# A change to a kernel

A Trainium2 kernel in raw Bass. Each change is traced through the code before it is run; then its result is given, and at the end why.

## The inputs

From the reference program:

~~~python
kernel_name = 'mk_gnn_resnorm_d2_gnn_r8_b22fe6'
~~~

The reference program's inputs, by name, type and shape:

~~~text
x: float32 [6250, 128]
src: int32 [200000]
dst: int32 [200000]
edge_attr_128: float32 [200000, 128]
L0_gnn_global_feats: float32 [256, 64]
L0_gnn_W: float32 [128, 320]
L1_gnn_W1: float32 [128, 128]
L1_gnn_b1: float32 [128]
L1_gnn_g1: float32 [128]
L1_gnn_bt1: float32 [128]
L1_gnn_We1: float32 [256, 128]
L1_gnn_be1: float32 [128]
L1_gnn_We2: float32 [128, 1]
L1_gnn_be2: float32 [1]
L1_gnn_Wn1: float32 [128, 128]
L1_gnn_bn1: float32 [128]
L1_gnn_Wn2: float32 [128, 1]
L1_gnn_bn2: float32 [1]
L1_gnn_Wg: float32 [256, 128]
L1_gnn_bg: float32 [128]
L1_gnn_g2: float32 [128]
L1_gnn_bt2: float32 [128]
~~~

## The kernel

This version passes the check below. Parts that the changes do not touch are left out, as marked.

~~~python
from contextlib import ExitStack
import concourse.bass as bass
from concourse import mybir
F32 = mybir.dt.float32
BF16 = mybir.dt.bfloat16
I32 = mybir.dt.int32
ALU = mybir.AluOpType
ACT = mybir.ActivationFunctionType
AX = mybir.AxisListType
DVE = mybir.EngineType.DVE
SP = mybir.EngineType.SP
P = 128
J = 4
CHUNK = P * J
W0 = 64
W = 40
PARTS = 3
# ... lines 18 to 22 left out
def gnn_pair(nc, n_nodes, n_edges, io):
    n_chunks = -(-n_edges // CHUNK)
    last_start = n_edges - CHUNK
    repeated = (n_chunks * CHUNK - n_edges) // J
    n_blocks = -(-n_nodes // P)
# ... lines 28 to 32 left out
    n_pairs = -(-n_chunks // 2)
    GB = 4
    n_groups = -(-n_blocks // GB)
    blocks_of = [min(GB, n_blocks - GB * g) for g in range(n_groups)]
# ... lines 37 to 42 left out
    with ctx:
        def sb(name, shape, dt=F32):
            return ctx.enter_context(nc.sbuf_tensor(name, shape, dt))
# ... lines 46 to 49 left out
        sums = sb("sums", [P, 2, columns])
        aggr = sums[:, 0, :]
        x_rows = sb("x_rows", [P, n_blocks, P])
        gathered = x_rows[:, :, :].rearrange("p b f -> p (b f)")[:, 0:G_SLOTS * J * 2 * P] \
            .rearrange("p (s j f) -> p s j f", s=G_SLOTS, j=J)
        x1_rows = sb("x1_rows", [P, n_blocks, P])
        h_cols = sb("h_cols", [P, padded])
        ring = sb("ring", [P, 21 * BANK])
        edge_ring = ring[:, 0:V_SLOTS * SUPER * J * P].rearrange("p (s c j f) -> p s c j f", s=V_SLOTS, c=SUPER, j=J)
        x1_flat = x1_rows[:, :, :].rearrange("p b f -> p (b f)")
        early = [0]
        def early_temp(cols):
            early[0] += cols
            assert early[0] <= n_blocks * P
            return x1_flat[:, early[0] - cols:early[0]]
# ... lines 65 to 77 left out
        widest = sb("widest", [1, 2])
        widest_i = sb("widest_i", [1, 1], I32)
        ident = sb("ident", [P, P])
        ident_b = sb("ident_b", [P, P], BF16)
        ones = sb("ones", [P, P])
        ones_b = sb("ones_b", [P, P], BF16)
        iota_i = sb("iota_i", [P, WP], I32)
        iota1_i = sb("iota1_i", [P, W0], I32)
        iota1 = sb("iota1", [P, W0])
        eps = sb("eps", [P, 1])
        w_node = sb("w_node", [P, P])
# ... lines 89 to 95 stand in the diff
        wg_h = sb("wg_h", [P, P])
        wg_a = sb("wg_a", [P, P])
# ... lines 98 to 107 stand in the diff
        pair_rows = sb("pair_rows", [P, 2, P])
        onehot3 = sb("onehot3", [P, 3, J, WP], BF16)
        onehot3_t = sb("onehot3_t", [WP, 2, J, P], BF16)
# ... lines 111 to 119 left out
        stats = sb("stats", [P, 2, GB, 6])
        moments = sb("moments", [P, 2, GB, 2])
        rstd = sb("rstd", [P, 2, GB])
# ... lines 123 to 128 stand in the diff
            at[0] += cols * depth
            a = a if dt == F32 else a.bitcast(dt)
            return a.rearrange("p (s c) -> p s c", s=depth)
        GC = GB * P
        pre = temp(GC)
        soft = temp(GC)
        y1 = temp(GC)
# ... lines 136 to 141 stand in the diff
        const_bank = bank[7]
        iota3_p = const_bank[:, 0:WP]
        iota1_p = const_bank[:, 128:128 + W]
        count_out = const_bank[:, 256:256 + n_blocks]
        names = {}
        def done(name):
            if name not in names:
                names[name] = sem("s_" + name)
            return names[name]
        def need(eng, name, n):
            if n >= 0:
                eng.wait_ge(done(name), n + 1)
        def loaded(eng, name, n=1):
            eng.wait_ge(done(name), 16 * n)
        def slot_uses(k, slots):
            return (n_groups - k + slots - 1) // slots
        def whole_blocks(g):
            return blocks_of[g] - (1 if g == n_groups - 1 and tail_nodes else 0)
        def out_dmas(k, end):
            return sum((whole_blocks(g) > 0) + (whole_blocks(g) < blocks_of[g]) for g in range(k, end, 2))
        def block_cols(g):
            return slice(g * GC, g * GC + blocks_of[g] * P)
# ... lines 164 to 182 left out
        XW_EVERY = 8
        def edge_sums(eng, out, values, hot):
            for j in range(J):
                last = eng.matmul(out, hot[:, j, :], values[:, j, :], start=(j == 0), stop=(j == J - 1), skip_group_check=True)
            return last
        def edge_counts(eng, out, hot):
            half = hot.bitcast(BF16).rearrange("p j (w t) -> p j w t", t=2)
            for j in range(J):
                last = eng.matmul(out, ones_b[:, :], half[:, j, :, 1], start=(j == 0), stop=(j == J - 1), skip_group_check=True)
# ... lines 192 to 198 left out
        def turn_onehot3(eng, out, hot):
            for j in range(J):
                last = eng.transpose(out[:, j, :], hot[:, j, :], ident_b[:, :])
            return last
        def dst_part(eng, out, hot_t, win):
            for j in range(J):
                last = eng.matmul(out[:, j, :], hot_t[:, j, :], win, start=True, stop=True, skip_group_check=True)
# ... lines 206 to 208 left out
        def edge_dots(eng, out, hid):
            for j in range(J):
                last = eng.scalar_tensor_tensor(hid[:, j, :], hid[:, j, :], 0.0, wide["we2"][:, :], ALU.max,
                                                ALU.mult, accum_out=out[:, j:j + 1])
            return last
        def weigh(eng, out, dst, wt):
            for j in range(J):
                last = eng.tensor_scalar(out[:, j, :], iota1_p, dst[:, j:j + 1], wt[:, j:j + 1], ALU.is_equal, ALU.mult)
            return last
        def weighted_sums(eng, out, rows_, hot):
            for j in range(J):
                last = eng.matmul(out, rows_[:, j, P:2 * P], hot[:, j, :], start=(j == 0), stop=(j == J - 1))
            return last
        def add_window(eng, table, start, width, part):
            return eng.tensor_tensor(table[..., bass.ds(start, width)], table[..., bass.ds(start, width)], part, ALU.add)
        def load_starts(table, c, engine):
            n = min(REGS, n_chunks - c)
            top = n_nodes - 1 if table is not start3_row else PARTS * (n_nodes - 1)
# ... lines 227 to 230 left out
        def further_windows(eng, layer, body):
            width = (W0, W)[layer]
            need(eng, "widest", 0)
# ... lines 234 to 245 left out
        def w1_bank(g):
            return bank[2 + 4 * (g % 2)]
        def turned(c):
            return bank[c % 2][0:WP, 0:J * P // 2].bitcast(BF16).rearrange("w (j e) -> w j e", j=J)
        def hidden(c):
            return bank[2 + c % 2][:, :].rearrange("p (j f) -> p j f", j=J)
        def window_out(c):
            return bank[4 + c % 2][:, 0:W]
        def pair_sums_of(c):
# ... lines 255 to 262 stand in the diff
            for g in range(row_groups):
                n = min(P, n_chunks - g * P)
                eng.dma_start(chunk_dst[0:n, g, :], io["dst_by_chunk"][g * P:g * P + n, :]).then_inc(done("chunk_dst"), 16)
# ... lines 266 to 278 left out
            need(eng, "pair_mm", n_pairs - 1)
            need(eng, "edge_row", 0)
            further_windows(eng, 0, far_edges)
            for g in range(n_groups):
                nb = blocks_of[g]
# ... lines 284 to 287 left out
                need(eng, "part2", g)
                eng.dma_start(dst_table[g * GC * PARTS:(g * GC + nb * P) * PARTS, :].rearrange("(b p s) f -> p b (s f)", p=P, s=PARTS),
                              dst_out[:, g % 2, 0:nb * PARTS * P].rearrange("p (b f) -> p b f", b=nb)).then_inc(done(f"dst_table{g % 2}"), 16)
            need(eng, "pad_rows", 0)
            eng.dma_start(dst_table[padded * PARTS:dst_rows * PARTS, :], pad_rows[:, :]).then_inc(done("dst_table_pad"), 16)
            loaded(eng, "dst_table_pad")
            for k in range(2):
                loaded(eng, f"dst_table{k}", slot_uses(k, 2))
# ... lines 296 to 319 left out
        def _(eng):
            eng.memset(ident[:, :], 0.0).then_inc(done("blank"), 1)
# ... lines 322 to 330 left out
            for m in (ident, ident_b):
                last = eng.affine_select(out=m[:, :], in_=m[:, :], compare_op=ALU.not_equal, fill=1.0, base=0,
                                         pattern=[[-1, P]], channel_multiplier=1)
            last.then_inc(done("constants"), 1)
# ... lines 335 to 340 left out
            eng.memset(sums[:, 1, :], 0.0).then_inc(done("zeroed"), 1)
            loaded(eng, "x_rows", 2 if tail_nodes else 1)
            eng.tensor_scalar(x_rows[:, :, :], x_rows[:, :, :], LN2, None, ALU.subtract).then_inc(done("x_less"), 1)
            need(eng, "x_less", 0)
            def residual(g):
                nb = blocks_of[g]
                need(eng, "soft_sum", g)
                y = y1[:, g % 2, 0:nb * P]
                xr = x_rows[:, g * GB:g * GB + nb, :].rearrange("p b f -> p (b f)")
                eng.tensor_tensor(y, y, xr, ALU.add).then_inc(done("res"), 1)
            def gain(g):
                nb = blocks_of[g]
                need(eng, "norm2", g)
                z = z1[:, g % 2, 0:nb * P].rearrange("p (b f) -> p b f", b=nb)
                eng.tensor_tensor(z, z, wide["g1"][:, :].unsqueeze(1).to_broadcast([P, nb, P]), ALU.mult).then_inc(done("gain"), 1)
                need(eng, "gain", g)
                eng.tensor_tensor(z, z, wide["bt1"][:, :].unsqueeze(1).to_broadcast([P, nb, P]), ALU.add).then_inc(done("offset"), 1)
            loaded(eng, "small", N_SMALL)
            run_stages(n_groups, [(2, residual), (NORM2_AT, gain)])
            loaded(eng, "lane_src")
            for k in range(min(SRC_SLOTS, n_groups)):
                loaded(eng, f"src_table{k}", slot_uses(k, SRC_SLOTS))
            need(eng, "res", n_groups - 1)
# ... lines 364 to 369 left out
            def far_gather(item, c, start, first):
                eng.wait_ge(done("far_src"), item)
                eng.tensor_tensor(far_token[:, :], far_src[:, :], far_src[:, :], ALU.add).then_inc(done("far_token"), 1)
                for j in range(J):
                    eng.indirect_dma_start(gathered[:, 0, j, :], None, src_table,
# ... lines 375 to 388 stand in the diff
                eng.dma_start(dst, src).then_inc(done("small"), 16)
            small = [
                (w_node[:, :], io["L0_W_t"][0:P, :]), (w_edge[:, :], io["L0_W_t"][P:2 * P, :]),
                (w_glob[:, :], io["L0_W_t"][2 * P:2 * P + 64, :]),
                (glob_col[:, :], io["L0_gnn_global_feats"][0:1, :].rearrange("a k -> k a")),
# ... lines 394 to 398 left out
                (bias[:, 0, :], io["L1_gnn_b1"].rearrange("(a k) -> a k", a=1).partition_broadcast(PARTS)),
                (bias[:, 1, :], io["L1_gnn_be1"].rearrange("(a k) -> a k", a=1).partition_broadcast(PARTS)),
                (wide["g1"][:, :], io["L1_gnn_g1"].rearrange("(a k) -> a k", a=1).partition_broadcast(P)),
                (wide["bt1"][:, :], io["L1_gnn_bt1"].rearrange("(a k) -> a k", a=1).partition_broadcast(P)),
                (wide["we2"][:, :], io["L1_gnn_We2"].rearrange("k a -> a k").partition_broadcast(P)),
                (wide["g2"][:, :], io["L1_gnn_g2"].rearrange("(a k) -> a k", a=1).partition_broadcast(P)),
                (wide["bt2"][:, :], io["L1_gnn_bt2"].rearrange("(a k) -> a k", a=1).partition_broadcast(P)),
            ]
            assert len(small) == N_SMALL
            for dst, src in small:
                load(dst, src)
            need(eng, "zeroed", 0)
            eng.dma_start(h_cols[:, 0:n_nodes], io["x_t"]).then_inc(done("x_cols"), 16)
            eng.dma_start(x_rows[:, 0:full_blocks, :], io["x"][0:full_blocks * P, :].rearrange("(b p) f -> p b f", p=P)).then_inc(done("x_rows"), 16)
            if tail_nodes:
                eng.dma_start(x_rows[0:tail_nodes, full_blocks, :], io["x"][full_blocks * P:n_nodes, :]).then_inc(done("x_rows"), 16)
            eng.dma_start(lane_src[:, :], io["src_by_lane"]).then_inc(done("lane_src"), 16)
            eng.preload_act_table_set("natural_log_exp_and_others")
            def xw_out(g):
                nb = blocks_of[g]
                need(eng, "xw_mm", g)
                eng.activation(x1_rows[:, g * GB:g * GB + nb, :].rearrange("p b f -> p (b f)"),
                               bank[4 + g % 2][:, 0:nb * P], ACT.Copy).then_inc(done("xw"), 1)
            for q in range(n_pairs):
                need(eng, "pair_mm", q)
                need(eng, "pair_turn", q - 2)
                r = pair_nodes(q)
                eng.activation(pair_rows[0:r, q % 2, :], bank[q % 2][0:r, 0:P], ACT.Copy).then_inc(done("pair_rows"), 1)
                if q and q % XW_EVERY == 0 and q // XW_EVERY <= n_groups:
                    xw_out(q // XW_EVERY - 1)
            for g in range(min((n_pairs - 1) // XW_EVERY, n_groups), n_groups):
                xw_out(g)
            def far_rows(item, c, start, first):
                eng.wait_ge(done("far_mm"), item)
                eng.activation(pair_rows[0:W0, 0, :], pair_sums_of(0), ACT.Copy).then_inc(done("far_rows"), 1)
            need(eng, "pair_turn", n_pairs - 1)
            further_windows(eng, 0, far_rows)
            def softplus(g):
                n = blocks_of[g] * P
                t = soft[:, g % 2, 0:n]
                need(eng, "pre", g)
                need(eng, "soft_sum", g - 2)
                eng.activation(t, pre[:, g % 2, 0:n], ACT.Abs).then_inc(done("act"), 1)
                eng.wait_ge(done("act"), 2 * g + 1)
                eng.activation(t, t, ACT.Exp, scale=-1.0).then_inc(done("act"), 1)
                eng.wait_ge(done("act"), 2 * g + 2)
                eng.activation(t, t, ACT.Ln, bias=1.0).then_inc(done("softlog"), 1)
            def inverse_std(g, ready, out, mom, name, freed):
                nb = blocks_of[g]
                need(eng, ready, g)
                need(eng, freed, g - 2)
                o = out[:, g % 2, 0:nb]
# ... lines 451 to 456 stand in the diff
                need(eng, "w1_mm", g - 2)
                eng.activation(x1_cols[:, g % 2, 0:n], bank[1][:, 0:n], ACT.Copy).then_inc(done("x1_cols"), 1)
            def relu(g):
                nb = blocks_of[g]
                need(eng, "offset", g)
                if g >= SRC_SLOTS:
                    loaded(eng, f"src_table{g % SRC_SLOTS}", g // SRC_SLOTS)
                o = src_out[:, g % SRC_SLOTS, 0:nb * 2 * P].rearrange("p (b f) -> p b f", b=nb)[:, :, P:2 * P]
                eng.activation(o, z1[:, g % 2, 0:nb * P].rearrange("p (b f) -> p b f", b=nb), ACT.Relu).then_inc(done("relu"), 1)
            def h_turned(g):
                n = blocks_of[g] * P
                need(eng, "h_turn", g)
                if g == 0:
                    need(eng, "xw_mm", n_groups - 1)
                eng.activation(h_cols[:, block_cols(g)], bank[3][:, 0:n], ACT.Copy).then_inc(done("h_cols"), 1)
            def src_rows(g):
                nb = blocks_of[g]
                need(eng, "src_mm", g)
                if g >= SRC_SLOTS:
                    loaded(eng, f"src_table{g % SRC_SLOTS}", g // SRC_SLOTS)
                o = src_out[:, g % SRC_SLOTS, 0:nb * 2 * P].rearrange("p (b f) -> p b f", b=nb)[:, :, 0:P]
                eng.activation(o, bank[4][:, 0:nb * P].rearrange("p (b f) -> p b f", b=nb), ACT.Copy).then_inc(done("src_rows"), 1)
            def part(g, k):
                return dst_out[:, g % 2, 0:blocks_of[g] * PARTS * P].rearrange("p (b s f) -> p b s f", s=PARTS, f=P)[:, :, k, :]
            def part0(g):
                nb = blocks_of[g]
                need(eng, "dst_mm", g)
                if g >= 2:
                    loaded(eng, f"dst_table{g % 2}", g // 2)
                eng.activation(part(g, 0), bank[5][:, 0:nb * P].rearrange("p (b f) -> p b f", b=nb), ACT.Copy).then_inc(done("part0"), 1)
            def part1(g):
                nb = blocks_of[g]
# ... lines 489 to 495 stand in the diff
            def hot_turned(c):
                need(eng, "hot_turn", c)
                need(eng, "hidden", c - 2)
                eng.activation(onehot3_t[:, c % 2, :, :], turned(c), ACT.Copy).then_inc(done("hot_t"), 1)
            def edge_weight(c):
                need(eng, "logit", c)
                need(eng, "weigh", c - 4)
                eng.activation(weight[:, c % 4, :], logit[:, c % 4, :], ACT.Sigmoid, bias=be2_all[:, 0:1]).then_inc(done("weight"), 1)
            run_stages(n_chunks, [(1, hot_turned), (3, edge_weight)])
            def far(item, c, start, first):
                eng.wait_ge(done("far_turn"), item)
                eng.activation(onehot3_t[:, 0, :, :], turned(0), ACT.Copy).then_inc(done("far_hot_t"), 1)
# ... lines 508 to 522 stand in the diff
            for g in range(row_groups):
                n = min(P, n_chunks - g * P)
                for k in range(2):
# ... lines 526 to 543 stand in the diff
                s = 2 * q // SUPER
                if 2 * q % SUPER == 0:
                    eng.wait_ge(edge_in[s % V_SLOTS], super_ready[s])
                need(eng, "hot", q)
# ... lines 548 to 561 stand in the diff
            for g in range(min(n_pairs // XW_EVERY, n_groups), n_groups):
                xw(g)
            def far_sums(item, c, start, first):
                eng.wait_ge(done("far_edges"), item * 16)
                eng.wait_ge(done("far_hot"), item)
# ... lines 567 to 581 stand in the diff
                    if turn:
                        last = eng.transpose(o, lhs(b), ident[:, :])
                    else:
                        last = eng.matmul(o, lhs(b), rhs, start=True, stop=added is None)
                        if added is not None:
                            last = eng.matmul(o, ones_b[0:PARTS, :], bias_parts[:, added, :], start=False, stop=True)
# ... lines 588 to 593 stand in the diff
                need(eng, "x1_cols", g - 1)
                per_block(g, bank[1], lambda b: x1_rows[:, g * GB + b, :], None, turn=True).then_inc(done("x1_turn"), 1)
            def w1_mm(g):
                need(eng, "x1_cols", g)
                need(eng, "norm2", g - 2)
                per_block(g, w1_bank(g), lambda b: x1_cols[:, g % 2, b * P:(b + 1) * P], w1[:, :], added=0).then_inc(done("w1_mm"), 1)
            def h_turn(g):
                need(eng, "relu", g)
                need(eng, "h_cols", g - 1)
                per_block(g, bank[3], lambda b: src_out[:, g % SRC_SLOTS, b * 2 * P + P:(b + 1) * 2 * P], None, turn=True).then_inc(done("h_turn"), 1)
            def table_mm(g):
                cols = lambda b: h_cols[:, (g * GB + b) * P:(g * GB + b + 1) * P]
                need(eng, "h_cols", g)
                need(eng, "src_rows", g - 1)
                per_block(g, bank[4], cols, we1_src[:, :]).then_inc(done("src_mm"), 1)
                need(eng, "rest", g - 1)
                per_block(g, bank[5], cols, we1_dst[:, :], added=1).then_inc(done("dst_mm"), 1)
            run_stages(n_groups, [(4, x1_turn), (5, w1_mm), (0, mean_mm), (NORM2_AT + 2, table_mm), (NORM2_AT + 1, h_turn)])
            need(eng, "rest", n_groups - 1)
            need(eng, "src_rows", n_groups - 1)
# ... lines 614 to 626 left out
            run_stages(n_chunks, [(0, hot_turn), (2, hidden_mm), (5, wsum)])
            def far(item, c, start, first):
# ... lines 629 to 631 left out
                eng.wait_ge(done("far_window"), item * 16)
                dst_part(eng, hidden(0), onehot3_t[:, 0, :, :], window[:, 0, :]).then_inc(done("far_hidden"), 1)
                eng.wait_ge(done("far_weigh"), item)
# ... lines 635 to 649 stand in the diff
            made = [0]
            def step(ins):
                made[0] += 1
                ins.then_inc(own, 1)
                eng.wait_ge(own, made[0])
            need(eng, "blank", 2)
            step(eng.tensor_copy(iota1[:, :], iota1_i[:, :]))
            eng.tensor_copy(iota3_p, iota_i[:, :])
            step(eng.tensor_copy(iota1_p, iota1_i[:, 0:W]))
            loaded(eng, "chunk_dst", row_groups)
            for g in range(row_groups):
                n = min(P, n_chunks - g * P)
                for k, op in enumerate((ALU.min, ALU.max)):
                    last = eng.tensor_reduce(extent[0:n, g, k:k + 1], chunk_dst[0:n, g, :], AX.X, op)
            last.then_inc(done("extent"), 1)
            need(eng, "extent", 0)
            need(eng, "constants", 0)
            for g in range(row_groups):
                n = min(P, n_chunks - g * P)
                for k in range(2):
                    if g:
                        eng.wait_ge(done("extent_mm"), 2 * (g - 1) + k + 1)
                    eng.tensor_scalar(diag[0:n, k, 0:n], ident[0:n, 0:n], extent[0:n, g, k:k + 1], None, ALU.mult).then_inc(done("diag"), 1)
            eng.wait_ge(done("extent_mm"), 2 * row_groups)
            low, high = bank[4][:, 0:n_chunks], bank[5][:, 0:n_chunks]
            eng.tensor_copy(starts[:, 0:n_chunks], low)
            eng.tensor_copy(start_row[0:1, 0:n_chunks], low[0:1, :])
            eng.tensor_scalar(start3_row[0:1, 0:n_chunks], low[32:33, :], float(PARTS), None, ALU.mult)
            step(eng.tensor_scalar(end_row[0:1, 0:n_chunks], high[64:65, :], 1.0, None, ALU.add))
            step(eng.tensor_tensor(reach[0:1, 0:n_chunks], high[0:1, :], starts[0:1, 0:n_chunks], ALU.subtract))
            step(eng.tensor_reduce(widest[0:1, 0:1], reach[0:1, 0:n_chunks], AX.X, ALU.max))
            eng.tensor_copy(widest_i[0:1, 0:1], widest[0:1, 0:1]).then_inc(done("widest"), 1)
            need(eng, "widest", 0)
            loaded(eng, "lane_dst_i")
            step(eng.tensor_copy(lane_dst[:, :, :], lane_dst_i[:, :, :]))
            step(eng.tensor_tensor(lane_dst[:, :, :], lane_dst[:, :, :],
                                   starts[:, 0:n_chunks].unsqueeze(2).to_broadcast([P, n_chunks, J]), ALU.subtract))
# ... lines 687 to 693 stand in the diff
            step(eng.tensor_tensor(bias_b[:, 2, :, :], bias_rest[:, :, :], bias_b[:, 1, :, :], ALU.subtract))
            step(eng.tensor_scalar(bias_parts[:, :, :], bias_b[:, 0, :, :], ident[0:PARTS, 0:1], None, ALU.mult))
            for k in range(1, PARTS):
                step(eng.scalar_tensor_tensor(bias_parts[:, :, :], bias_b[:, k, :, :], ident[0:PARTS, k:k + 1],
                                              bias_parts[:, :, :], ALU.mult, ALU.add))
            eng.sem_inc(done("bias_parts"), 1)
            need(eng, "zeroed", 0)
            regs = None
            def hot(q):
                need(eng, "pair_mm", q - 2)
                for c in range(2 * q, min(2 * q + 2, n_chunks)):
                    last = make_onehot(eng, onehot[:, c % 4, :, :], lane_dst[:, c, :])
                last.then_inc(done("hot"), 1)
            def acc(q):
                nonlocal regs
                need(eng, "pair_turn", q)
                for c in range(2 * q, min(2 * q + 2, n_chunks)):
                    if c % REGS == 0:
# ... lines 712 to 718 stand in the diff
                eng.drain()
                eng.tensor_scalar(shift[:, :], shift[:, :], float(width), None, ALU.add)
                eng.drain()
                eng.tensor_scalar(dst_out_, lane_dst[:, bass.ds(c, 1), :].rearrange("p a j -> p (a j)"), shift[:, 0:1], None, ALU.subtract)
                eng.drain()
            def far_sums(item, c, start, first):
                far_item(item, c, start, first, W0, far_dst[:, :])
                make_onehot(eng, onehot[:, 0, :, :], far_dst[:, :]).then_inc(done("far_hot"), 1)
                eng.wait_ge(done("far_turn0"), item)
                add_window(eng, sums[:, :, :], start, W0, pair_out(0)[:, :, 0, :]).then_inc(done("far_acc"), 1)
                eng.wait_ge(done("far_acc"), item + 1)
            need(eng, "acc", n_chunks - 1)
# ... lines 731 to 740 stand in the diff
                for b in range(blocks_of[g]):
                    k = g * GB + b
                    last = eng.scalar_tensor_tensor(pre[:, g % 2, b * P:(b + 1) * P], bank[0][:, b * P:(b + 1) * P],
                                                    inv_count[:, k:k + 1], x1_rows[:, k, :], ALU.mult, ALU.add)
                last.then_inc(done("pre"), 1)
            def soft_sum(g):
                nb = blocks_of[g]
                n = nb * P
                need(eng, "softlog", g)
                t = soft[:, g % 2, 0:n]
                need(eng, "norm1", g - 2)
                y = y1[:, g % 2, 0:n]
                eng.scalar_tensor_tensor(y, pre[:, g % 2, 0:n], 0.0, t, ALU.max, ALU.add).then_inc(done("soft_sum"), 1)
# ... lines 754 to 776 stand in the diff
            def norm2(g):
                need(eng, "rstd2", g)
                need(eng, "relu", g - 2)
                normalize(g, lambda b: z1[:, g % 2, b * P:(b + 1) * P], w1_bank(g), rstd2, moments2).then_inc(done("norm2"), 1)
            def rest_(g):
                nb = blocks_of[g]
                three = dst_out[:, g % 2, 0:nb * PARTS * P].rearrange("p (b s f) -> p b s f", s=PARTS, f=P)
                r = rest[:, g % 2, 0:nb * P].rearrange("p (b f) -> p b f", b=nb)
                need(eng, "part0", g)
                need(eng, "part2", g - 2)
                eng.tensor_tensor(r, bank[5][:, 0:nb * P].rearrange("p (b f) -> p b f", b=nb), three[:, :, 0, :], ALU.subtract).then_inc(done("rest"), 1)
            def part2(g):
                nb = blocks_of[g]
                three = dst_out[:, g % 2, 0:nb * PARTS * P].rearrange("p (b s f) -> p b s f", s=PARTS, f=P)
# ... lines 791 to 800 stand in the diff
                need(eng, "hidden", c)
                eng.wait_ge(gather_in[c % G_SLOTS], 16 * J * (c // G_SLOTS + 1))
                add_src_part(eng, hidden(c), gathered[:, c % G_SLOTS, :, :]).then_inc(done("hidden_sum"), 1)
# ... lines 804 to 811 left out
            def acc2(c):
                nonlocal regs
                if c % REGS == 0:
                    regs = load_starts(start_row, c, DVE)
                need(eng, "wsum", c)
# ... lines 817 to 822 stand in the diff
                eng.wait_ge(done("far_token"), item)
                eng.tensor_copy(far_src[:, :], lane_src[:, bass.ds(c * J, J)]).then_inc(done("far_src"), 1)
                eng.wait_ge(done("far_hidden"), item)
# ... lines 826 to 832 left out
                add_window(eng, aggr, start, W, window_out(0)).then_inc(done("far_acc2"), 1)
                eng.wait_ge(done("far_acc2"), item + 1)
            need(eng, "acc2", n_chunks - 1)
            eng.sem_inc(done("far_acc2"), 1)
# ... lines 837 to 874 stand in the diff
    for t in range(n + max(d for d, _ in stages)):
        for d, f in stages:
            if 0 <= t - d < n:
                f(t - d)
def kernel(**inputs):
# ... lines 880 to 895 left out
    for name in ("W1", "b1", "g1", "bt1", "We1", "be1", "We2", "be2", "Wg", "bg", "g2", "bt2"):
# ... lines 897 to 901 left out
    io["out"] = nc.dram_tensor("out_rows", (n_nodes, P), F32, kind="ExternalOutput").ap()
    gnn_pair(nc, n_nodes, n_edges, io)
    r = run_bass_kernel_spmd(nc, [{"in_" + k: np.ascontiguousarray(a) for k, a in arrays.items()}], core_ids=[0])
    return r.results[0]["out_rows"]
~~~

## The check

Each version is built for the chip and then run in the instruction-level simulator with its race detector on. The run must end, and the outputs must be finite and agree with the reference within bounds. A version can fail by a data race, a semaphore race, a deadlock, NaN or inf, wrong values, a read of memory that it has not written, or a refusal by the build. The simulator fills memory that was never written with NaN and refuses most reads of bytes that still belong to an earlier tile.

## Change 1, to the kernel above

~~~diff
--- before.py
+++ after.py
@@ -89,7 +89,7 @@
         w_edge = sb("w_edge", [P, P])
         w_glob = sb("w_glob", [64, P])
         glob_col = sb("glob_col", [64, 1])
-        glob = sb("glob", [64, P])
+        glob = sb("glob", [64, PARTS])
         w1 = sb("w1", [P, P])
         we1_src = sb("we1_src", [P, P])
         we1_dst = sb("we1_dst", [P, P])
@@ -98,10 +98,10 @@
         bg_col = sb("bg_col", [P, 1])
         be2_all = sb("be2_all", [P, 1])
         behind = ring[0:PARTS, V_SLOTS * SUPER * J * P:]
-        bias = behind[:, 0:2 * P].rearrange("p (v f) -> p v f", v=2)
-        bias_rest = behind[:, 2 * P:4 * P].rearrange("p (v f) -> p v f", v=2)
-        bias_b = behind[:, 4 * P:7 * P].bitcast(BF16).rearrange("p (k v f) -> p k v f", k=PARTS, v=2)
-        bias_parts = sb("bias_parts", [PARTS, 2, P], BF16)
+        bias = behind[:, 0:3 * P].rearrange("p (v f) -> p v f", v=3)
+        bias_rest = behind[:, 3 * P:6 * P].rearrange("p (v f) -> p v f", v=3)
+        bias_b = behind[:, 6 * P:6 * P + PARTS * 3 * P // 2].bitcast(BF16).rearrange("p (k v f) -> p k v f", k=PARTS, v=3)
+        bias_parts = sb("bias_parts", [PARTS, 3, P], BF16)
         inv_count = sb("inv_count", [P, n_blocks])
         wide = {n: sb(n + "_all", [P, P]) for n in ("g1", "bt1", "we2", "g2", "bt2")}
         onehot = sb("onehot", [P, 4, J, W0])
@@ -123,6 +123,7 @@
         stats2 = sb("stats2", [P, 2, GB, 6])
         moments2 = sb("moments2", [P, 2, GB, 2])
         rstd2 = sb("rstd2", [P, 2, GB])
+        offset = sb("offset", [P, 2, GB])
         at = [0]
         def temp(cols, dt=F32, depth=2):
             a = ring[:, at[0]:at[0] + cols * depth]
@@ -136,6 +137,11 @@
         x1_cols = temp(GC)
         z1 = temp(GC)
         rest = temp(GC)
+        assert n_blocks <= P
+        moments_all = rest[:, 0, 0:2 * n_blocks].rearrange("p (b t) -> p b t", t=2)
+        rstd_all = rest[:, 0, 2 * P:2 * P + n_blocks]
+        offset_all = rest[:, 0, 3 * P:3 * P + n_blocks]
+        mix_rows = x_rows
         src_out = temp(2 * GC, depth=SRC_SLOTS)
         dst_out = temp(GC * PARTS // 2, BF16)
         bank = [ctx.enter_context(nc.psum_tensor(f"bank{i}", [P, BANK], F32)) for i in range(8)]
@@ -255,8 +261,10 @@
             return bank[c // 2 % 2][c % 2 * W0:(c % 2 + 1) * W0, 0:P]
         def pair_nodes(q):
             return min(2, n_chunks - 2 * q) * W0
+        def pair_bank(q):
+            return bank[(2, 3, 6)[q % 3]]
         def pair_out(q):
-            return bank[2 + q % 2][:, 0:4 * W0].rearrange("p (t k w) -> p t k w", t=2, k=2)
+            return pair_bank(q)[:, 0:4 * W0].rearrange("p (t k w) -> p t k w", t=2, k=2)
         block = ctx.enter_context(nc.Block())
         @block.sync
         def _(eng):
@@ -375,14 +383,16 @@
                                            bass.IndirectOffsetOnAxis(ap=far_src[:, j:j + 1], axis=0)).then_inc(done("far_gather"), 16)
             need(eng, "wsum", n_chunks - 1)
             further_windows(eng, 1, far_gather)
-            def gain2(g):
+            need(eng, "acc2_all", 0)
+            for g in range(n_groups):
+                cols = block_cols(g)
+                need(eng, "mix", g - 2)
+                eng.tensor_tensor(soft[:, g % 2, 0:blocks_of[g] * P], aggr[:, cols], h_cols[:, cols], ALU.subtract).then_inc(done("apart"), 1)
+            for g in range(n_groups):
                 nb = blocks_of[g]
                 z = z1[:, g % 2, 0:nb * P].rearrange("p (b f) -> p b f", b=nb)
                 need(eng, "out_norm", g)
                 eng.tensor_tensor(z, z, wide["g2"][:, :].unsqueeze(1).to_broadcast([P, nb, P]), ALU.mult).then_inc(done("gain2"), 1)
-                need(eng, "gain2", g)
-                eng.tensor_tensor(z, z, wide["bt2"][:, :].unsqueeze(1).to_broadcast([P, nb, P]), ALU.add).then_inc(done("offset2"), 1)
-            run_stages(n_groups, [(0, gain2)])
         @block.scalar
         def _(eng):
             def load(dst, src):
@@ -451,6 +461,14 @@
                 eng.activation(o, mom[:, g % 2, 0:nb, 1], ACT.Ln, bias=eps[:, 0:1]).then_inc(done(name + "_ln"), 1)
                 need(eng, name + "_ln", g)
                 eng.activation(o, o, ACT.Exp, scale=-0.5).then_inc(done(name), 1)
+            def act_normalize(g, out, y, rs):
+                for b in range(blocks_of[g]):
+                    last = eng.activation(out(b), y[:, b * P:(b + 1) * P], ACT.Identity, bias=offset[:, g % 2, b:b + 1],
+                                          scale=rs[:, g % 2, b:b + 1])
+                return last
+            def norm1(g):
+                need(eng, "offset1", g)
+                act_normalize(g, lambda b: x1_rows[:, g * GB + b, :], y1[:, g % 2, :], rstd).then_inc(done("norm1"), 1)
             def x1_turned(g):
                 n = blocks_of[g] * P
                 need(eng, "x1_turn", g)
@@ -489,7 +507,7 @@
                 need(eng, "rest", g)
                 eng.activation(part(g, 1), rest[:, g % 2, 0:nb * P].rearrange("p (b f) -> p b f", b=nb), ACT.Copy).then_inc(done("part1"), 1)
             run_stages(n_groups, [
-                (NORM2_AT + 2, h_turned), (4, x1_turned), (1, softplus),
+                (4, norm1), (NORM2_AT + 2, h_turned), (4, x1_turned), (1, softplus),
                 (3, lambda g: inverse_std(g, "moments1", rstd, moments, "rstd1", "norm1")),
                 (NORM2_AT + 3, src_rows), (NORM2_AT + 3, part0), (NORM2_AT + 4, part1), (NORM2_AT + 1, relu),
                 (5, lambda g: inverse_std(g, "moments2", rstd2, moments2, "rstd2", "norm2"))])
@@ -508,15 +526,38 @@
                 eng.wait_ge(done("far_logit"), item)
                 eng.activation(weight[:, 0, :], logit[:, 0, :], ACT.Sigmoid, bias=be2_all[:, 0:1]).then_inc(done("far_weight"), 1)
             further_windows(eng, 1, far)
-            for g in range(n_groups):
+            def gate(g):
                 n = blocks_of[g] * P
                 need(eng, "gate_mm", g)
-                need(eng, "mix", g - 2)
+                need(eng, "mix_mul", g - 2)
                 eng.activation(pre[:, g % 2, 0:n], bank[g % 2][:, 0:n], ACT.Sigmoid, bias=bg_col[:, 0:1]).then_inc(done("gate"), 1)
+            def mix_out(g):
+                nb = blocks_of[g]
+                need(eng, "mix_turn", g)
+                eng.activation(mix_rows[:, g * GB:g * GB + nb, :].rearrange("p b f -> p (b f)"), bank[2 + g % 2][:, 0:nb * P],
+                               ACT.Copy).then_inc(done("mix_rows"), 1)
+            run_stages(n_groups, [(0, gate), (2, mix_out)])
             eng.preload_act_table_set("natural_log_exp_and_others")
+            need(eng, "moments3", n_groups - 1)
+            eng.activation(rstd_all, moments_all[:, :, 1], ACT.Ln, bias=eps[:, 0:1]).then_inc(done("rstd3_ln"), 1)
+            need(eng, "rstd3_ln", 0)
+            eng.activation(rstd_all, rstd_all, ACT.Exp, scale=-0.5).then_inc(done("rstd3"), 1)
+            need(eng, "offset3", 0)
+            def out_norm(g):
+                need(eng, "mix_rows", g)
+                need(eng, "res2", g - 2)
+                for b in range(blocks_of[g]):
+                    k = g * GB + b
+                    last = eng.activation(z1[:, g % 2, b * P:(b + 1) * P], mix_rows[:, k, :], ACT.Identity,
+                                          bias=offset_all[:, k:k + 1], scale=rstd_all[:, k:k + 1])
+                last.then_inc(done("out_norm"), 1)
+            def out_rows(g):
+                need(eng, "offset4", g)
+                if g >= 2:
+                    loaded(eng, f"out{g % 2}", out_dmas(g % 2, g))
+                act_normalize(g, lambda b: y1[:, g % 2, b * P:(b + 1) * P], x1_cols[:, g % 2, :], rstd2).then_inc(done("out_rows"), 1)
             run_stages(n_groups, [
-                (0, lambda g: inverse_std(g, "moments3", rstd, moments, "rstd3", "out_norm")),
-                (1, lambda g: inverse_std(g, "moments4", rstd2, moments2, "rstd4", "out_rows"))])
+                (0, out_norm), (2, lambda g: inverse_std(g, "moments4", rstd2, moments2, "rstd4", "out_rows")), (3, out_rows)])
         @block.tensor
         def _(eng):
             need(eng, "constants", 0)
@@ -526,18 +567,21 @@
                     need(eng, "diag", 2 * g + k)
                     eng.matmul(bank[4 + k][:, g * P:g * P + n], ones[0:n, :], diag[0:n, k, 0:n],
                                start=True, stop=True, skip_group_check=True).then_inc(done("extent_mm"), 1)
+            loaded(eng, "small", N_SMALL)
+            need(eng, "glob", 0)
+            eng.matmul(bank[4][0:PARTS, 0:P], glob[:, :], w_glob[:, :], start=True, stop=True,
+                       skip_group_check=True).then_inc(done("glob_mm"), 1)
             def xw(g):
                 nb = blocks_of[g]
                 if g == 0:
                     loaded(eng, "x_cols")
-                    need(eng, "glob", 0)
-                    need(eng, "widest", 0)
+                    need(eng, "bias_parts", 0)
                 need(eng, "xw", g - 2)
                 for b in range(nb):
                     o = bank[4 + g % 2][:, b * P:(b + 1) * P]
                     n0 = (g * GB + b) * P
                     eng.matmul(o, h_cols[:, n0:n0 + P], w_node[:, :], start=True, stop=False)
-                    last = eng.matmul(o, glob[:, :], w_glob[:, :], start=False, stop=True)
+                    last = eng.matmul(o, ones_b[0:PARTS, :], bias_parts[:, 2, :], start=False, stop=True)
                 last.then_inc(done("xw_mm"), 1)
             def pair_mm(q):
                 chunks = range(2 * q, min(2 * q + 2, n_chunks))
@@ -548,14 +592,14 @@
                 need(eng, "pair_rows", q - 2)
                 for c in chunks:
                     edge_sums(eng, pair_sums_of(c), edge_ring[:, s % V_SLOTS, c % SUPER, :, :], onehot[:, c % 4, :, :])
-                need(eng, "acc", 2 * (q - 2) + 1)
+                need(eng, "acc", 2 * (q - 3) + 1)
                 for c in chunks:
                     last = edge_counts(eng, pair_out(q)[:, 1, c % 2, :], onehot[:, c % 4, :, :])
                 last.then_inc(done("pair_mm"), 1)
             def pair_turn(q):
                 need(eng, "pair_rows", q)
                 r = pair_nodes(q)
-                eng.transpose(bank[2 + q % 2][:, 0:r], pair_rows[0:r, q % 2, :], ident[0:r, 0:r]).then_inc(done("pair_turn"), 1)
+                eng.transpose(pair_bank(q)[:, 0:r], pair_rows[0:r, q % 2, :], ident[0:r, 0:r]).then_inc(done("pair_turn"), 1)
                 if q % XW_EVERY == XW_EVERY - 1 and q // XW_EVERY < n_groups:
                     xw(q // XW_EVERY)
             run_stages(n_pairs, [(0, pair_mm), (1, pair_turn)])
@@ -567,15 +611,10 @@
                 edge_sums(eng, pair_sums_of(0), edge_ring[:, 0, 0, :, :], onehot[:, 0, :, :])
                 edge_counts(eng, pair_out(0)[:, 1, 0, :], onehot[:, 0, :, :]).then_inc(done("far_mm"), 1)
                 eng.wait_ge(done("far_rows"), item)
-                eng.transpose(bank[2][:, 0:P], pair_rows[:, 0, :], ident[:, :]).then_inc(done("far_turn0"), 1)
+                eng.transpose(pair_bank(0)[:, 0:P], pair_rows[:, 0, :], ident[:, :]).then_inc(done("far_turn0"), 1)
             need(eng, "acc", n_chunks - 1)
             further_windows(eng, 0, far_sums)
             need(eng, "acc_all", 0)
-            need(eng, "bias_parts", 0)
-            for b in range(n_blocks):
-                last = eng.matmul(count_out[:, b:b + 1], sums[0:1, 1, b * P:(b + 1) * P], ones[0:1, 0:1],
-                                  start=True, stop=True, skip_group_check=True)
-            last.then_inc(done("count_mm"), 1)
             def per_block(g, out, lhs, rhs, added=None, turn=False):
                 for b in range(blocks_of[g]):
                     o = out[:, b * P:(b + 1) * P]
@@ -588,6 +627,10 @@
                 return last
             def mean_mm(g):
                 need(eng, "pre", g - 1)
+                for b in range(g * GB, g * GB + blocks_of[g]):
+                    last = eng.matmul(count_out[:, b:b + 1], sums[0:1, 1, b * P:(b + 1) * P], ones[0:1, 0:1],
+                                      start=True, stop=True, skip_group_check=True)
+                last.then_inc(done("count_mm"), 1)
                 per_block(g, bank[0], lambda b: sums[:, 0, (g * GB + b) * P:(g * GB + b + 1) * P], w_edge[:, :]).then_inc(done("mean_mm"), 1)
             def x1_turn(g):
                 need(eng, "norm1", g)
@@ -635,15 +678,16 @@
                 weighted_sums(eng, window_out(0), gathered[:, 0, :, :], weighted[:, 0, :, :]).then_inc(done("far_wsum"), 1)
             further_windows(eng, 1, far)
             need(eng, "acc2_all", 0)
-            for g in range(n_groups):
+            def gate_mm(g):
                 n = blocks_of[g] * P
                 need(eng, "gate", g - 2)
                 eng.matmul(bank[g % 2][:, 0:n], wg_h[:, :], h_cols[:, block_cols(g)], start=True, stop=False)
                 eng.matmul(bank[g % 2][:, 0:n], wg_a[:, :], aggr[:, block_cols(g)], start=False, stop=True).then_inc(done("gate_mm"), 1)
-            for g in range(n_groups):
+            def mix_turn(g):
                 need(eng, "mix", g)
-                need(eng, "out_norm", g - 2)
+                need(eng, "mix_rows", g - 2)
                 per_block(g, bank[2 + g % 2], lambda b: aggr[:, (g * GB + b) * P:(g * GB + b + 1) * P], None, turn=True).then_inc(done("mix_turn"), 1)
+            run_stages(n_groups, [(0, gate_mm), (2, mix_turn)])
         @block.vector
         def _(eng):
             own = done("dve")
@@ -687,7 +731,9 @@
             if repeated:
                 step(eng.memset(lane_dst[0:repeated, n_chunks - 1, :], -1.0))
             loaded(eng, "small", N_SMALL)
-            eng.tensor_copy(glob[:, :], glob_col[:, 0:1].to_broadcast([64, P])).then_inc(done("glob"), 1)
+            eng.tensor_copy(glob[:, :], glob_col[:, 0:1].to_broadcast([64, PARTS])).then_inc(done("glob"), 1)
+            need(eng, "glob_mm", 0)
+            step(eng.tensor_copy(bias[:, 2, :], bank[4][0:PARTS, 0:P]))
             step(eng.tensor_copy(bias_b[:, 0, :, :], bias[:, :, :]))
             step(eng.tensor_tensor(bias_rest[:, :, :], bias[:, :, :], bias_b[:, 0, :, :], ALU.subtract))
             step(eng.tensor_copy(bias_b[:, 1, :, :], bias_rest[:, :, :]))
@@ -712,7 +758,7 @@
                         regs = load_starts(start_row, c, DVE)
                     need(eng, "acc", c - 1)
                     add_window(eng, sums[:, :, :], regs[c % REGS], W0, pair_out(q)[:, :, c % 2, :]).then_inc(done("acc"), 1)
-            run_stages(n_pairs, [(0, hot), (2, acc)])
+            run_stages(n_pairs, [(3, acc), (0, hot)])
             def far_item(item, c, start, first, width, dst_out_):
                 with eng.If(start < first + (width + 1)):
                     eng.memset(shift[:, :], 0.0).then_inc(done("far_new"), 1)
@@ -731,10 +777,11 @@
             eng.sem_inc(done("far_acc"), 1)
             further_windows(eng, 0, far_sums)
             eng.sem_inc(done("acc_all"), 1)
-            need(eng, "count_mm", 0)
-            step(eng.tensor_scalar(inv_count[:, :], count_out, 1.0, None, ALU.max))
-            step(eng.reciprocal(inv_count[:, :], inv_count[:, :]))
             def pre_(g):
+                need(eng, "count_mm", g)
+                some = slice(g * GB, g * GB + blocks_of[g])
+                step(eng.tensor_scalar(inv_count[:, some], count_out[:, some], 1.0, None, ALU.max))
+                step(eng.reciprocal(inv_count[:, some], inv_count[:, some]))
                 need(eng, "mean_mm", g)
                 need(eng, "xw", g)
                 need(eng, "soft_sum", g - 2)
@@ -754,23 +801,28 @@
             def moments1_(g):
                 need(eng, "res", g)
                 row_moments(g, y1[:, g % 2, :], stats, moments, "rstd1", "moments1")
-            def row_moments(g, y, st, mom, used, name):
-                nb = blocks_of[g]
-                need(eng, used, g - 2)
+            def bn_moments(g, y, st, out, name):
+                nb = blocks_of[g]
                 for b in range(nb):
                     last = eng.bn_stats(st[:, g % 2, b, :], y[:, b * P:(b + 1) * P])
                 last.then_inc(done(name + "_stats"), 1)
                 need(eng, name + "_stats", g)
                 for b in range(nb):
-                    last = eng.bn_aggr(mom[:, g % 2, b, :], st[:, g % 2, b, :])
+                    last = eng.bn_aggr(out[:, b, :], st[:, g % 2, b, :])
                 last.then_inc(done(name), 1)
+            def row_moments(g, y, st, mom, used, name):
+                need(eng, used, g - 2)
+                bn_moments(g, y, st, mom[:, g % 2, :, :], name)
             def normalize(g, out, y, rs, mom):
                 for b in range(blocks_of[g]):
                     last = eng.tensor_scalar(out(b), y[:, b * P:(b + 1) * P], mom[:, g % 2, b, 0:1], rs[:, g % 2, b:b + 1], ALU.subtract, ALU.mult)
                 return last
-            def norm1(g):
-                need(eng, "rstd1", g)
-                normalize(g, lambda b: x1_rows[:, g * GB + b, :], y1[:, g % 2, :], rstd, moments).then_inc(done("norm1"), 1)
+            def row_offset(g, mom, rs, ready, used, name):
+                nb = blocks_of[g]
+                need(eng, ready, g)
+                need(eng, used, g - 2)
+                eng.scalar_tensor_tensor(offset[:, g % 2, 0:nb], mom[:, g % 2, 0:nb, 0], -1.0, rs[:, g % 2, 0:nb],
+                                         ALU.mult, ALU.mult).then_inc(done(name), 1)
             def moments2_(g):
                 need(eng, "w1_mm", g)
                 row_moments(g, w1_bank(g), stats2, moments2, "rstd2", "moments2")
@@ -791,10 +843,17 @@
                 r = rest[:, g % 2, 0:nb * P].rearrange("p (b f) -> p b f", b=nb)
                 need(eng, "part1", g)
                 eng.tensor_tensor(three[:, :, 2, :], r, three[:, :, 1, :], ALU.subtract).then_inc(done("part2"), 1)
-            run_stages(n_groups, [(4, norm1), (1, pre_), (2, soft_sum), (3, moments1_), (NORM2_AT, norm2), (5, moments2_), (NORM2_AT + 3, rest_), (NORM2_AT + 4, part2)])
+            run_stages(n_groups, [(4, lambda g: row_offset(g, moments, rstd, "rstd1", "norm1", "offset1")), (1, pre_), (2, soft_sum), (3, moments1_), (NORM2_AT, norm2), (5, moments2_), (NORM2_AT + 3, rest_), (NORM2_AT + 4, part2)])
             need(eng, "mean_mm", n_groups - 1)
             step(eng.memset(aggr, 0.0))
+            def x1_offset(g):
+                nb = blocks_of[g]
+                need(eng, "x1_turn", g)
+                x = x1_rows[:, g * GB:g * GB + nb, :]
+                eng.tensor_tensor(x, x, wide["bt2"][:, :].unsqueeze(1).to_broadcast([P, nb, P]), ALU.add).then_inc(done("x1_offset"), 1)
             def hot3(c):
+                if c % XW_EVERY == XW_EVERY - 1 and c // XW_EVERY < n_groups:
+                    x1_offset(c // XW_EVERY)
                 need(eng, "hot_turn", c - 3)
                 make_onehot3(eng, onehot3[:, c % 3, :, :], lane_dst[:, c, :]).then_inc(done("hot3"), 1)
             def src_part(c):
@@ -817,6 +876,8 @@
                 need(eng, "acc2", c - 1)
                 add_window(eng, aggr, regs[c % REGS], W, window_out(c)).then_inc(done("acc2"), 1)
             run_stages(n_chunks, [(0, hot3), (4, weigh_), (3, src_part), (3, logits), (6, acc2)])
+            for g in range(min(n_chunks // XW_EVERY, n_groups), n_groups):
+                x1_offset(g)
             def far(item, c, start, first):
                 far_item(item, c, start, first, W, far_dst[:, :])
                 make_onehot3(eng, onehot3[:, 0, :, :], far_dst[:, :]).then_inc(done("far_hot3"), 1)
@@ -837,38 +898,33 @@
             eng.sem_inc(done("far_token"), 1)
             further_windows(eng, 1, far)
             eng.sem_inc(done("acc2_all"), 1)
-            for g in range(n_groups):
+            def mix(g):
                 cols = block_cols(g)
-                n = blocks_of[g] * P
-                d = soft[:, g % 2, 0:n]
-                need(eng, "gate_mm", g)
-                step(eng.tensor_tensor(d, aggr[:, cols], h_cols[:, cols], ALU.subtract))
+                d = soft[:, g % 2, 0:blocks_of[g] * P]
                 need(eng, "gate", g)
-                step(eng.tensor_tensor(d, d, pre[:, g % 2, 0:n], ALU.mult))
+                need(eng, "apart", g)
+                eng.tensor_tensor(d, d, pre[:, g % 2, 0:blocks_of[g] * P], ALU.mult).then_inc(done("mix_mul"), 1)
+                need(eng, "mix_mul", g)
                 eng.tensor_tensor(aggr[:, cols], d, h_cols[:, cols], ALU.add).then_inc(done("mix"), 1)
             def moments3(g):
-                need(eng, "mix_turn", g)
-                row_moments(g, bank[2 + g % 2], stats, moments, "rstd3", "moments3")
-            def out_norm(g):
-                need(eng, "rstd3", g)
-                need(eng, "offset2", g - 2)
-                need(eng, "res2", g - 2)
-                normalize(g, lambda b: z1[:, g % 2, b * P:(b + 1) * P], bank[2 + g % 2], rstd, moments).then_inc(done("out_norm"), 1)
+                need(eng, "mix_rows", g)
+                y = mix_rows[:, g * GB:g * GB + blocks_of[g], :].rearrange("p b f -> p (b f)")
+                bn_moments(g, y, stats, moments_all[:, g * GB:g * GB + blocks_of[g], :], "moments3")
+            run_stages(n_groups, [(3, moments3), (1, mix)])
+            need(eng, "rstd3", 0)
+            eng.scalar_tensor_tensor(offset_all, moments_all[:, :, 0], -1.0, rstd_all, ALU.mult, ALU.mult).then_inc(done("offset3"), 1)
             def residual2(g):
                 nb = blocks_of[g]
                 n = nb * P
-                need(eng, "offset2", g)
+                need(eng, "gain2", g)
                 need(eng, "out_rows", g - 2)
+                need(eng, "x1_offset", g)
                 y = x1_cols[:, g % 2, 0:n]
                 eng.tensor_tensor(y, z1[:, g % 2, 0:n], x1_rows[:, g * GB:g * GB + nb, :].rearrange("p b f -> p (b f)"), ALU.add).then_inc(done("res2"), 1)
                 need(eng, "res2", g)
-                row_moments(g, y, stats2, moments2, "rstd4", "moments4")
-            def out_rows(g):
-                need(eng, "rstd4", g)
-                if g >= 2:
-                    loaded(eng, f"out{g % 2}", out_dmas(g % 2, g))
-                normalize(g, lambda b: y1[:, g % 2, b * P:(b + 1) * P], x1_cols[:, g % 2, :], rstd2, moments2).then_inc(done("out_rows"), 1)
-            run_stages(n_groups, [(0, moments3), (1, out_norm), (2, residual2), (3, out_rows)])
+                row_moments(g, y, stats2, moments2, "offset4", "moments4")
+            run_stages(n_groups, [
+                (1, residual2), (2, lambda g: row_offset(g, moments2, rstd2, "rstd4", "out_rows", "offset4"))])
 N_SMALL = 18
 NORM2_AT = 6
 def run_stages(n, stages):
~~~

### Trace

1. The diff in order.
- `glob` becomes [64, 3]. `bias`, `bias_rest`, `bias_b` and `bias_parts` get a third vector.
- New `offset`, plus `moments_all`, `rstd_all`, `offset_all` inside `rest` slot 0, and `mix_rows = x_rows`.
- `pair_bank` rotates banks 2, 3, 6.
- gpsimd: `apart` is added, and `gain2` loses its bt2 add.
- scalar: takes `norm1`, `mix_out`, `out_norm`, `out_rows`.
- tensor: `glob_mm` in bank 4, bias row in `xw`, `acc` distance 3, `count_mm` per group in bank 7, `gate_mm` and `mix_turn` staged together.
- vector: copy into `bias[:, 2, :]`, `acc` before `hot`, per-group `inv_count`, `row_offset`, `x1_offset`, `mix`, staged `moments3` and `residual2`.

2. Does the larger `behind` fit? It now ends at 6*128 + 3*3*128//2 = 768+576 = 1344 columns, against 896 before. The temps are six of 2*GC (GC = 512), src_out and dst_out of 1536. `BANK` and the ring slots are in left-out lines. With BANK = 512 the ring is 10752 columns, and the old 896 allowed at most 19 chunks of 512. `2 * q % SUPER == 0` indexes whole pairs, which suggests an even SUPER, so 18 chunks, leaving 1536. The printed lines show no overflow. The bf16 view holds 576*2 = 1152 = 3*3*128 elements, as its rearrange needs.

3. Who writes the third bias? Vector increments `glob`. Tensor then writes `bank[4][0:PARTS, 0:P]` from lhsT [64,3] and rhs [64,128], giving [3,128]. Vector waits `glob_mm` and copies to `bias[:, 2, :]`. The DMAs for indices 0 and 1 are covered by `loaded(eng, "small", N_SMALL)`. Tensor can reach `glob_mm`, since the diag waits precede it and vector has issued those. Could `glob_mm` overwrite `low` while it is read? The reads of `low` stand before `widest`, and `glob` follows several waited steps on the strict-FIFO Vector queue. `xw(0)` waits `bias_parts`, after the copy out of bank 4. Each of the three rows holds one part of the same vector, and `ones_b[0:PARTS, :]` adds them: the value is right.

4. Three-bank rotation. q=0,1,2 use banks 2,3,6, and q=3 uses 2 after `need(acc, 1)`, that is value 2: both chunks of pair 0. Vector at t=3 runs acc(0), then hot(3). acc(0) waits pair_turn(0), which tensor runs at t=1. hot(3) waits pair_mm(1). In the middle, t=10: acc(7) needs pair_turn(7), tensor t=8, whose pair_mm(8) needs hot(8) and acc of pair 5, vector t=8. No cycle. At the end acc runs three more trips without hot. Bank 6 is next used by `w1_bank(1)`, after `acc_all`.

5. Bank 7 with counts per group: can tensor write while vector reads? count_mm(g) stands after `need(eng, "pre", g - 1)`. Vector's reads of count_out in pre_(g-1) precede that increment, and pre_(g) waits count_mm g. For g=0 the iota readers are before `acc_all`. The Trainium skill's PSUM page puts collisions at bank × quadrant, and this chain keeps the two engines apart. `start=True` clears bits, not the iota data.

6. Layer 1 handoff. At t=4 vector runs row_offset(0), needing rstd1(0), produced by scalar at t=3 from moments1(0) (vector t=3). Scalar norm1(0) at t=4 waits offset1(0). Tensor x1_turn(0) waits norm1(0), then scalar x1_turned(0) later in t=4. Slot 0 returns at g=2: soft_sum(2), vector t=4, waits norm1(0). row_offset(0) stands first in that trip, so its input is already issued. inverse_std(2), scalar t=5, waits norm1(0), done at 4. row_offset(2) waits norm1(0). moments(2) is written at vector t=5, after soft_sum(2)'s wait for norm1(0), which itself waited offset1(0), so row_offset(0) has read it. A middle g=6 repeats this at t=9 and 10, and the tail only drops stages. The formula (mean * -1) * rstd as bias with scale rstd equals (y-mean)*rstd.

7. `x1_offset`. Each call waits x1_turn(g), the last reader of normalized x1 before the residual. Calls come at c=7, 15, ..., giving min(n_chunks//8, n_groups) of them, and the trailing loop starts at that number: every group once. The old sum z*g2+bt2+x1 becomes z*g2+(x1+bt2).

8. `mix_rows` over `x_rows`. `gathered` also lives there. wsum reads precede acc2, then `acc2_all`, gate_mm, gate, mix, mix_turn, mix_out: ordered. gpsimd residual reads ended before the gathers (`need(eng, "res", n_groups - 1)`). Every block's 128 rows are written by mix_out, so no unwritten row reaches bn_stats.

9. Gate phase. apart(g) waits mix(g-2). mix(g) waits gate(g) and apart(g), and gate(g) waits gate_mm(g), so both readers of aggr finish before it is overwritten. `pre` slot reuse is held by mix_mul(g-2). Vector t=3: moments3(0) waits mix_rows(0), scalar t=2, from mix_turn(0), tensor t=2, from mix(0), vector t=1. gate(2) ahead of mix_out(0) waits mix_mul(0), also t=1. mix_turn(2) waits mix_rows(0) before reusing bank 2. It closes for a middle trip and for the tail likewise.

10. Statistics in `rest`. Widths are 2*n_blocks ≤ 256 at 0, then 256 and 384, each under the assert. Earlier readers of rest are part1, waited by part2 on vector, and part2 itself. Scalar waits moments3 of the last group, vector waits rstd3, and scalar waits offset3 before out_norm. No loop.

11. Final stages. Scalar out_norm(2) at t=2 waits res2(0): vector t=1, after gain2(0), after out_norm(0). inverse_std(0) at t=2 waits moments4(0), vector t=1. row_offset(0), vector t=2, waits rstd4(0). Before it residual2(1) needs gain2(1) and out_norm(1), scalar t=1. out_rows(0) at t=3 waits offset4(0). residual2(2), vector t=3, needs out_rows(0), and gain2(2) from out_norm(2) at t=2. Scalar t=3 begins with out_norm(3), needing res2(1), vector t=2: available. residual2(2)'s moments wait offset4(0), t=2 on the same queue. For y1, out_rows(2) waits the output DMAs of its slot. gpsimd leaves the apart loop after the mix waits, before any gain2 is needed.

12. Legality. GpSimd touches only SBUF in the new lines. Scalar's bias and scale are [P,1] fp32. The skill's ScalarE page lists identity among functions generated to one ULP and copy/identity as filler in every set.

13. Weighing. The left-out lines (ring size, store waits) carry residual doubt. The riskiest new access is soft_sum(g) overwriting y1 while scalar normalizes from it, closed by `need(eng, "norm1", g - 2)` with row_offset placed first. No fault was met, and a pass is the forecast.

Verdict before the run: it passes the check (chance of passing: 85 in 100).

### Result

The version passed the check.

## Why change 1 passed

A near version failed with a data race:

~~~text
PsumBankConflict: PSUM bank conflict (core 0): Activation READ(bank2) and the earlier DVE READ(bank2) both use PSUM bank 2, partitions 0-31, and nothing orders them: the earlier instruction is DVE instruction #5513 and engine Activation is only synchronized with DVE instructions through #5509.
Prior Instruction I-40596 : DVE BNStats out=[dt.float32@stats_set+18:[[48, 128], [1, 6]]] in=[dt.float32@bank2_set+384:[[512, 128], [1, 128]]]  update:S[s_moments3_stats]++1
[cut]
~~~

From that version to this one:

~~~diff
--- before.py
+++ after.py
@@ -687,5 +687,4 @@
                 need(eng, "mix", g)
                 need(eng, "mix_rows", g - 2)
-                need(eng, "moments3", g - 2)
                 per_block(g, bank[2 + g % 2], lambda b: aggr[:, (g * GB + b) * P:(g * GB + b + 1) * P], None, turn=True).then_inc(done("mix_turn"), 1)
             run_stages(n_groups, [(0, gate_mm), (2, mix_turn)])
@@ -909,7 +908,8 @@
                 eng.tensor_tensor(aggr[:, cols], d, h_cols[:, cols], ALU.add).then_inc(done("mix"), 1)
             def moments3(g):
-                need(eng, "mix_turn", g)
-                bn_moments(g, bank[2 + g % 2], stats, moments_all[:, g * GB:g * GB + blocks_of[g], :], "moments3")
-            run_stages(n_groups, [(2, moments3), (1, mix)])
+                need(eng, "mix_rows", g)
+                y = mix_rows[:, g * GB:g * GB + blocks_of[g], :].rearrange("p b f -> p (b f)")
+                bn_moments(g, y, stats, moments_all[:, g * GB:g * GB + blocks_of[g], :], "moments3")
+            run_stages(n_groups, [(3, moments3), (1, mix)])
             need(eng, "rstd3", 0)
             eng.scalar_tensor_tensor(offset_all, moments_all[:, :, 0], -1.0, rstd_all, ALU.mult, ALU.mult).then_inc(done("offset3"), 1)
~~~

The easiest place to break was the new `mix_out`, where Activation copies `bank[2 + g % 2]` after `need(eng, "mix_turn", g)`. Two engines reading one PSUM bank without an order conflict, even though neither writes. The message states this as READ against READ, and the Trainium skill's PSUM page says the same per bank and 32-partition quadrant.

In the near version `moments3` also waited only for `mix_turn` and ran BNStats on the same bank. The message names that instruction: DVE BNStats on bank2 at column 384, the fourth block, updating `s_moments3_stats`. It was unordered with an Activation READ of bank 2. The Activation instruction is cut from the message, but `mix_out`'s copy is the only Activation read of that bank in this phase. The near version's tensor wait `need(eng, "moments3", g - 2)` ordered the later PE write behind DVE. It did nothing between the two readers of one group.

The passing version has `need(eng, "mix_rows", g)` and feeds `bn_moments` from `mix_rows`, which is SBUF. Activation is then the only reader of banks 2 and 3 in this phase. `need(eng, "mix_rows", g - 2)` in `mix_turn` therefore protects each slot's rewrite, and dropping the tensor wait on `moments3` is harmless. In the kernel before the change DVE read these banks too, but no Activation copy of them existed in that phase.

The trace in hindsight. The forecast was right. Step 9 came nearest: it has `moments3(0)` wait for `mix_rows(0)` and bank 2 reused only after it. It never asked whether two engines read that bank at once, and step 13 ranked the `y1` overwrite as riskiest, so the real risk was closed only in passing. False: step 5, "For g=0 the iota readers are before `acc_all`". `weigh` reads `iota1_p` in the second edge loop, after `acc_all`. That is harmless, because Vector first waits for the last `mean_mm`, which follows the last `count_mm` on the tensor queue, and the counts occupy other columns of bank 7. Step 6's "t=9 and 10" for g=6 holds for the handoff, `moments1_(6)` and `inverse_std(6)` at t=9, `row_offset(6)` and `norm1(6)` at t=10. Step 2 guessed an even SUPER from `2 * q % SUPER == 0` and took BANK as 512, both from left-out lines. The pass settles the fit and the absence of a simulated deadlock. The chip was not run.

To carry over. When a change adds a second engine that reads a PSUM bank, check that the two readers are ordered with each other, not only with the writer, or that one of them now reads the SBUF copy behind a wait on that copy.
